# A change to a kernel

A Trainium2 kernel in Tile for eight cores. Each change is traced through the code before it is run; then its result is given, and at the end why.

## The inputs

From the reference program:

~~~python
kernel_name = 'mk_cond_resid_d1_seqx_r2_6301cc'
_drawn_inputs = setup_float32
def setup_float32(seed: int=0):
    np.random.seed(seed)
    _w = jnp.asarray
    def _rec_inputs():
        import jax
        import jax.numpy as jnp
        _rk = jax.random.key(0)
        x = -0.0002928 + 1 * jax.random.normal(jax.random.fold_in(_rk, 1), (8, 512, 512), jnp.float32)
        _lenS = 512 - jax.random.randint(jax.random.fold_in(_rk, 7), (8,), 0, max(1, 512 // 4) + 1, jnp.int32)
        _lenS2 = 512 - jax.random.randint(jax.random.fold_in(_rk, 8), (8,), 0, max(1, 512 // 4) + 1, jnp.int32)
        cond_1024 = 0.0061147 + 1.02565 * jax.random.normal(jax.random.fold_in(_rk, 11), (8, 512), jnp.float32)
        return (x, cond_1024)
    x, cond_1024 = _rec_inputs()
    def _L0_cond_setup():
        import jax, jax.numpy as jnp
        import numpy as np
        D_MODEL = 512
        NUM_HEADS = 16
        HEAD_DIM = D_MODEL // NUM_HEADS
        def _split_heads(t):
            B, S, _ = t.shape
            return t.reshape(B, S, NUM_HEADS, HEAD_DIM).transpose(0, 2, 1, 3)
        key = jax.random.key(0)
        ks = jax.random.split(key, 8)
        B, S = (4, 512)
        scale = 1.0 / np.sqrt(D_MODEL)
        return {'x': jax.random.normal(ks[0], (B, S, D_MODEL), jnp.float32), 'tokens': jax.random.normal(ks[1], (B, 1, D_MODEL), jnp.float32), 'Wq': jax.random.normal(ks[2], (D_MODEL, D_MODEL), jnp.float32) * scale, 'bq': jnp.zeros((D_MODEL,), jnp.float32), 'Wk': jax.random.normal(ks[3], (D_MODEL, D_MODEL), jnp.float32) * scale, 'bk': jnp.zeros((D_MODEL,), jnp.float32), 'Wv': jax.random.normal(ks[4], (D_MODEL, D_MODEL), jnp.float32) * scale, 'bv': jnp.zeros((D_MODEL,), jnp.float32)}
    _L0_cond_all = _L0_cond_setup()
    _L0_cond_in = {k: v for k, v in _L0_cond_all.items() if k in ('Wq', 'bq', 'Wk', 'bk', 'Wv', 'bv')}
    del _L0_cond_all
    return {'x': x, 'cond_1024': cond_1024, 'L0_cond_Wq': _L0_cond_in['Wq'], 'L0_cond_bq': _L0_cond_in['bq'], 'L0_cond_Wk': _L0_cond_in['Wk'], 'L0_cond_bk': _L0_cond_in['bk'], 'L0_cond_Wv': _L0_cond_in['Wv'], 'L0_cond_bv': _L0_cond_in['bv']}
def setup_float32(seed=0):
    import zlib
    import numpy as np
    out = dict(_drawn_inputs(seed))
    spreads = {'L0_cond_bq': (0.0, 0.38), 'L0_cond_bk': (0.0, 0.8), 'L0_cond_bv': (0.0, 0.1)}
    factors = {}
    for name, (base, spread) in spreads.items():
        noise = np.random.default_rng([zlib.crc32(name.encode()), seed]).standard_normal(out[name].shape)
        drawn = base * np.exp(spread * noise) if base else spread * noise
        out[name] = jnp.asarray(drawn.astype(out[name].dtype))
    for name, factor in factors.items():
        out[name] = (out[name] * factor).astype(out[name].dtype)
    return out
def setup_inputs():
    return {k: jnp.asarray(v).astype(jnp.bfloat16) for k, v in setup_float32(0).items()}
~~~

## The kernel

This version passes the check below.

~~~python
import math
import concourse.bass as bass
from concourse import mybir
from concourse.libnrt import (
    PhysicalAddress,
    get_dma_mask_from_physical,
    logical_to_physical_core_id,
)
from concourse.masks import make_identity
BF = mybir.dt.bfloat16
F32 = mybir.dt.float32
ACT = mybir.ActivationFunctionType
ALU = mybir.AluOpType
ENG = mybir.EngineType
R = 8
S = 512
D = 512
H = 16
HD = 32
P = 128
NT = S // P
NG = 4
ARMS = 128
HP = P // 2
HS = S // 2
XW = S + 16
NREC = (NG * NT + 2) * 4
SUM_MIN, SUM_MAX = 1e-30, 1e30
C2 = 2 * P
def input_shard_spec():
    return {}
def _peer(arm, rank):
    lg = arm.logical - arm.logical % 8 + rank
    phys = logical_to_physical_core_id(lg, node_id_4=arm.node_id_4, trn_type="TRN2")
    return PhysicalAddress.from_phys(phys, node_id=arm.node_id_4)
def _mask(arm, src, dst):
    return get_dma_mask_from_physical(_peer(arm, src).phys, _peer(arm, dst).phys)
def kernel(tc, ins, outs):
    nc = tc.nc
    x, cond = ins["x"], ins["cond_1024"]
    wq, wk, wv = ins["L0_cond_Wq"], ins["L0_cond_Wk"], ins["L0_cond_Wv"]
    bq, bv = ins["L0_cond_bq"], ins["L0_cond_bv"]
    ov = outs[0][:, :, :].rearrange("r (t p) d -> p t r d", p=P)
    scale = 1.0 / math.sqrt(HD)
    with (
        tc.sbuf_pool(name="const", bufs=1) as const,
        tc.sbuf_pool(name="work", bufs=3) as work,
        tc.sbuf_pool(name="probs", bufs=1) as probs,
        tc.psum_pool(name="ps_s", bufs=3) as ps_s,
        tc.psum_pool(name="ps_m", bufs=2) as ps_m,
    ):
        recv_a = [const.tile([P, R, 2, C2], BF, name=f"recv_a{k}") for k in range(2)]
        recv_b = [const.tile([P if k < NT - 1 else HP, R, C2], BF, name=f"recv_b{k}") for k in range(NT + 1)]
        xT = const.tile([P, NT, XW], BF, name="xT")
        w0T = [const.tile([P, NT, P], BF, name=f"w0T{k}") for k in range(2)]
        wqT = const.tile([P, NT, D - P], BF, name="wqT")
        wkT = const.tile([P, NT, D - P], BF, name="wkT")
        wvT = const.tile([P, NT, D], BF, name="wvT")
        w0 = const.tile([P, 2, D], BF, name="w0")
        xs = const.tile([P, NT, D], BF, name="xs")
        bvb = const.tile([P, D], BF, name="bvb")
        xb = const.tile([P, NT, D], F32, name="xb")
        xs2 = const.tile([HP, C2], BF, name="xs2")
        xb2 = const.tile([HP, C2], F32, name="xb2")
        bqT = const.tile([P, NT], BF, name="bqT")
        vsb = [const.tile([P, NT, H // 2, HD + 1], BF, name=f"vsb{c}") for c in range(2)]
        ident = const.tile([P, P], BF, name="ident")
        junk = const.tile([P, HS], BF, name="junk")
        dummy = const.tile([P, 1], F32, name="dummy")
        nc.vector.memset(junk[:], 0.0)
        recs = const.tile([P, NREC], F32, name="recs")
        in_range = const.tile([P, NREC], F32, name="in_range")
        flags = const.tile([P, R], F32, name="flags")
        xn = const.tile([P, NT, D], BF, name="xn")
        q_all = const.tile([P, NG, S], BF, name="q_all")
        k_all = const.tile([P, NG, S], BF, name="k_all")
        v_all = const.tile([P, NT, H, HD + 1], BF, name="v_all")
        ones = const.tile([P, 1], F32, name="ones")
        unsafe = const.tile([1, 1], mybir.dt.int32, name="unsafe")
        def piece_a(q):
            return recv_a[q // 2][:, 0, q % 2]
        nc.vector.memset(dummy[:], 0.0)
        with tc.manual_schedule(engines={ENG.SP, ENG.Pool, ENG.Activation}):
            nc.sync.dma_start(w0[:, 1], wk[0:P, :])
            nc.scalar.dma_start(w0[:, 0], wq[0:P, :])
            make_identity(nc, ident[:])
            for arm in tc.SwitchCoreId([ENG.SP, ENG.Pool], n=ARMS):
                me = arm.logical % R
                nc.sync.dma_start_transpose(xT[:, :, HS:S], x[me, 0:HS])
                nc.sync.dma_start_transpose(xT[:, :, 0:HS], x[me, HS:])
                nc.gpsimd.dma_start(
                    xT[:, :, S], cond[me].rearrange("(t p) -> p t", p=P), allow_slow_non_contiguous=True
                )
            nc.scalar.activation(dummy[:], dummy[:], ACT.Exp)
            nc.scalar.dma_start(bqT[:], bq[:].rearrange("(t p) -> p t", p=P), allow_slow_non_contiguous=True)
            nc.sync.dma_start_transpose(wkT[:], wk[P:D, :])
            nc.sync.dma_start_transpose(wqT[:], wq[P:D, :])
            nc.sync.dma_start_transpose(wvT[:], wv[:, :])
            for arm in tc.SwitchCoreId([ENG.SP], n=ARMS):
                me = arm.logical % R
                for t in range(NT):
                    nc.sync.dma_start(xs[:, t], x[me, t * P : (t + 1) * P])
                nc.sync.dma_start(xs2[:], x[me, S - HP :, C2:])
            nc.sync.dma_start(bvb[:], bv[:].partition_broadcast(P))
        nc.vector.memset(recs[HP:, NREC - 16 :], 1.0)
        nc.vector.memset(flags[:], float(NREC))
        nc.vector.memset(ones[:], 1.0)
        for c in range(2):
            nc.vector.memset(vsb[c][:, :, :, HD : HD + 1], 1.0)
        for t in range(NT):
            nc.gpsimd.tensor_tensor(xb[:, t], xs[:, t], bvb[:], op=ALU.add)
        nc.gpsimd.tensor_tensor(xb2[:], xs2[:], bvb[0:HP, C2:], op=ALU.add)
        qT = [const.tile([P, S], BF, name=f"qT{g}") for g in range(NG)]
        kT = [const.tile([P, S], BF, name=f"kT{g}") for g in range(NG)]
        weighed = []
        where = {}
        def w_cols(n, g):
            if g == 0:
                return w0T[n]
            return (wqT, wkT)[n][:, :, (g - 1) * P : g * P]
        def proj(n, g, half):
            w = w_cols(n, g)
            c0, c1 = (0, HS) if half else (HS, S + (n == 0 and g > 0))
            ps = ps_m.tile([P, HS + 1], F32, name="ps", tag="m")
            for kt in range(NT):
                nc.tensor.matmul(ps[:, 0 : c1 - c0], w[:, kt], xT[:, kt, c0:c1], start=kt == 0, stop=kt == NT - 1)
            ts = slice(half * HS, (half + 1) * HS)
            if n == 0:
                bias = qb[:, g : g + 1] if half else ps[:, HS : HS + 1]
                nc.vector.tensor_scalar(
                    qT[g][:, ts],
                    ps[:, 0:HS],
                    bias,
                    None if half else bq2[:, g : g + 1],
                    op0=ALU.add,
                    op1=ALU.bypass if half else ALU.add,
                )
                if not half:
                    nc.vector.tensor_tensor(qb[:, g : g + 1], bias, bq2[:, g : g + 1], op=ALU.add)
            else:
                nc.vector.tensor_copy(kT[g][:, ts], ps[:, 0:HS])
        def first_bias():
            ps = ps_s.tile([P, 1], F32, name="ps", tag="s")
            for c in range(NT):
                nc.tensor.matmul(ps[:], w0T[0][:, c], xT[:, c, S : S + 1], start=c == 0, stop=c == NT - 1)
            nc.vector.tensor_tensor(qb[:, 0:1], ps[:], bq2[:, 0:1], op=ALU.add)
        def first_q(q):
            ps = ps_m.tile([P, P], F32, name="ps", tag="m")
            ts = slice(q * P, (q + 1) * P)
            for c in range(NT):
                nc.tensor.matmul(
                    ps[:], w0T[0][:, c], xT[:, c, HS + ts.start : HS + ts.stop], start=c == 0, stop=c == NT - 1
                )
            if q:
                nc.vector.tensor_scalar(qT[0][:, ts], ps[:], qb[:, 0:1], None, op0=ALU.add)
            else:
                nc.scalar.activation(qT[0][:, ts], ps[:], ACT.Identity, bias=qb[:, 0:1])
        def first_k(kt):
            ps = (ps_s if kt else ps_m).tile([P, P], F32, name="ps", tag="s" if kt else "m")
            for c in range(NT):
                nc.tensor.matmul(
                    ps[:], w0T[1][:, c], xT[:, c, HS + kt * P : HS + (kt + 1) * P], start=c == 0, stop=c == NT - 1
                )
            nc.scalar.copy(kT[0][:, kt * P : (kt + 1) * P], ps[:])
        def first_scores(q, *kts):
            n = len(kts) * P
            sc = [ps_s.tile([P, 2, S], F32, name="s") for _ in range(2)]
            pt = [probs.tile([P, 2, n], BF, name=f"first{q}{kts[0]}_{j}") for j in range(2)]
            for j in range(2):
                for m, kt in enumerate(kts):
                    for b in range(2):
                        r = slice((2 * j + b) * HD, (2 * j + b + 1) * HD)
                        nc.tensor.matmul(
                            sc[j][:, b, m * P : (m + 1) * P],
                            kT[0][r, kt * P : (kt + 1) * P],
                            qT[0][r, q * P : (q + 1) * P],
                            start=True,
                            stop=True,
                            skip_group_check=True,
                        )
                        where[2 * j + b, kt, q, None] = (pt[j], b, m * P)
                nc.scalar.activation(pt[j][:], sc[j][:, :, 0:n], ACT.Exp, scale=scale)
                yield
        def proj_k(g):
            ps = ps_m.tile([P, 2, HS], F32, name="ps", tag="m")
            for kt in range(NT):
                nc.tensor.matmul(
                    ps[:].rearrange("p b c -> p (b c)"),
                    w_cols(1, g)[:, kt],
                    xT[:, kt, 0:S],
                    start=kt == 0,
                    stop=kt == NT - 1,
                )
            for half in range(2):
                nc.vector.tensor_copy(kT[g][:, half * HS : (half + 1) * HS], ps[:, 1 - half])
        def proj_v(c, *tt):
            pv = ps_m.tile([P, len(tt), C2], F32, name="pv", tag="m")
            for u, t in enumerate(tt):
                c0 = (t * P + HS) % S
                for kt in range(NT):
                    nc.tensor.matmul(
                        pv[:, u],
                        xT[:, kt, c0 : c0 + P],
                        wvT[:, kt, c * C2 : (c + 1) * C2],
                        start=kt == 0,
                        stop=kt == NT - 1,
                        skip_group_check=True,
                    )
            nc.vector.tensor_copy(
                vsb[c][:, tt[0] : tt[0] + len(tt), :, 0:HD], pv[:].rearrange("p t (h d) -> p t h d", d=HD)
            )
        lo2, hi2, all4 = (0, 1), (2, 3), (0, 1, 2, 3)
        blocks = [((0,), kts, qts, None) for kts in (lo2, hi2) for qts in (lo2, hi2)]
        for g, qts in ((1, lo2), (1, hi2), (2, lo2), (3, lo2)):
            blocks += [((g,), lo2, qts, None), ((g,), hi2, qts, None)]
        blocks += [((g,), all4, (2,), None) for g in (2, 3)]
        blocks += [((2, 3), all4, (3,), k) for k in (0, 1)]
        def scores(w):
            gs, kts, qts, k = blocks[w]
            lo = qts[0] * P + (k or 0) * HP
            n = len(qts) * P if k is None else HP
            sc = [ps_s.tile([P, 2, S], F32, name="s") for _ in range(2)]
            pt = [probs.tile([P, 2, S], BF, name=f"pt{w}_{j}") for j in range(2)]
            for hs in [range(4)] if w > 1 else [range(2), range(2, 4)]:
                for m, (g, kt) in enumerate((g, kt) for g in gs for kt in kts):
                    for hh in hs:
                        r = slice(hh * HD, (hh + 1) * HD)
                        nc.tensor.matmul(
                            sc[hh // 2][:, hh % 2, m * n : (m + 1) * n],
                            kT[g][r, kt * P : (kt + 1) * P],
                            qT[g][r, lo : lo + n],
                            start=True,
                            stop=True,
                            skip_group_check=True,
                        )
                        for j, q in enumerate(qts):
                            where[4 * g + hh, kt, q, k] = (pt[hh // 2], hh % 2, m * n + j * P)
            for j in range(2):
                last = (w, j) == (len(blocks) - 1, 1)
                for cs in (slice(0, S), slice(S, S + HS), slice(S + HS, 2 * S)) if last else [slice(0, 2 * S)]:
                    dst, src = (a[:].rearrange("p b c -> p (b c)")[:, cs] for a in (pt[j], sc[j]))
                    nc.scalar.activation(dst, src, ACT.Exp, scale=scale)
        def steps(*units, k=None, heads=(0, 1, 2, 3)):
            n = P if k is None else HP
            nh, h0 = len(heads), heads[0]
            if k and (h0 == 0 or units == (15,)):
                end = ps_s.tile([P, 2, S], F32, name="end", tag="s")
                acc = end[0:n, 0, 0 : len(units) * nh * (HD + 1)].rearrange("p (u h d) -> p u h d", h=nh, d=HD + 1)
            else:
                acc = ps_m.tile([n, len(units), nh, HD + 1], F32, name="acc", tag="m")
            for u, i in enumerate(units):
                for hh in heads:
                    for kt in range(NT):
                        pt, b, col = where[i // NT * 4 + hh, kt, i % NT, k]
                        nc.tensor.matmul(
                            acc[:, u, hh - h0],
                            pt[:, b, col : col + n],
                            vsb[i // NT // 2][:, kt, 4 * (i // NT % 2) + hh],
                            start=kt == 0,
                            stop=kt == NT - 1,
                            skip_group_check=True,
                        )
            yield
            c0 = sum(weighed)
            weighed.append(len(units) * nh)
            rec = recs[0:n, c0 : c0 + weighed[-1]].rearrange("p (u h o) -> p u h o", h=nh, o=1)
            nc.vector.reciprocal(rec, acc[:, :, :, HD : HD + 1])
            yield
            if k is not None:
                row, res = recv_b[NT - 1 + k][:, 0], xb2[:] if k else xb[0:HP, NT - 1, C2:]
            if h0 == 3:
                for u, i in enumerate(units):
                    cs = slice((i // NT - 2) * P + h0 * HD, (i // NT - 2) * P + (h0 + 1) * HD)
                    nc.vector.scalar_tensor_tensor(
                        row[:, cs], acc[:, u, 0, 0:HD], rec[:, u, 0], res[:, cs], op0=ALU.mult, op1=ALU.add
                    )
                return
            tmp = work.tile([n, len(units), nh, HD], F32, name="tmp")
            nc.vector.tensor_tensor(
                tmp[:], acc[:, :, :, 0:HD], rec.broadcast_to([n, len(units), nh, HD]), op=ALU.mult
            )
            yield
            if k is not None:
                dst, res = (
                    a.rearrange("p (u c) -> p u c", c=P)[:, :, h0 * HD : (h0 + nh) * HD]
                    for a in (row, res)
                )
                add = nc.gpsimd if k or h0 else nc.vector
                add.tensor_tensor(dst, tmp[:].rearrange("p u h d -> p u (h d)"), res, op=ALU.add)
                return
            for u, i in enumerate(units):
                g, q = divmod(i, NT)
                cs = slice((g % 2) * P, (g % 2 + 1) * P)
                dst = piece_a(q) if g < 2 else recv_b[q][:, 0]
                add = nc.vector if g == 3 else nc.gpsimd
                add.tensor_tensor(
                    dst[:, cs], tmp[:, u].rearrange("p h d -> p (h d)"), xb[:, q, g * P : (g + 1) * P], op=ALU.add
                )
        def weigh(*units):
            for _ in steps(*units):
                pass
        qb = const.tile([P, NG], F32, name="qb")
        bq2 = const.tile([P, NG], F32, name="bq2")
        with tc.collective(replica_groups=[list(range(R))], shared_outs=[t[:] for t in recv_a + recv_b + [flags]], sems=9) as cc:
            done = cc.sems[7]
            def exchange(*pieces):
                for arm in tc.SwitchCoreId([ENG.Pool, ENG.SP], n=ARMS):
                    me = arm.logical % R
                    if me == 0 and pieces[0][0] == 0:
                        cc.wait_entry_barrier(synchronizes=[t[:] for t in recv_a + recv_b + [flags]])
                    for slot, buf, stores in pieces:
                        if me:
                            to = _peer(arm, 0)
                            cc.remote_dma(
                                buf(me),
                                buf(0),
                                remote_sem=cc.sems[slot],
                                local_sem=done,
                                pid=to.pnc,
                                routing_id=to.rid,
                                dma_engine_mask=_mask(arm, me, 0),
                            )
                        else:
                            n = sum(bin(_mask(arm, r, 0)).count("1") for r in range(1, R))
                            cc.wait_inc(cc.sems[slot], n, acquire=[src for _, src in stores])
                            for dst, src in stores:
                                if dst is None:
                                    continue
                                nc.sync.dma_start(dst, src)
            def send_a(k):
                exchange(
                    (
                        k,
                        lambda r: recv_a[k][:, r].rearrange("p t c -> p (t c)"),
                        [(ov[:, 2 * k + t, :, 0:C2], recv_a[k][:, :, t]) for t in range(2)],
                    )
                )
            def send_b(q):
                exchange((2 + q, lambda r: recv_b[q][:, r], [(ov[:, q, :, C2:D], recv_b[q][:])]))
            def send_b3(j):
                b = recv_b[NT - 1 + j]
                n = HP // (1 + j)
                parts = [slice(r, r + n) for r in range(0, HP, n)]
                exchange(
                    (
                        NT + 1 + j,
                        lambda r: b[:, r],
                        [(ov[j * HP + rs.start : j * HP + rs.stop, NT - 1, :, C2:D], b[rs]) for rs in parts],
                    )
                )
            with tc.manual_schedule(engines={ENG.PE, ENG.Activation, ENG.DVE}):
                def spin(n):
                    warm = ps_m.tile([P, HS], F32, name="warm", tag="m")
                    for j in range(4 * n):
                        cs = slice(j % 4 * HP, (j % 4 + 1) * HP)
                        nc.tensor.matmul(warm[:, cs], junk[:, 0:P], junk[:, cs], start=True, stop=True)
                def go(*parts):
                    for part in parts:
                        next(part, None)
                f0, f1, f2 = first_scores(0, 0), first_scores(0, 1), first_scores(1, 0, 1)
                spin(10)
                for n in (1, 0):
                    tp = ps_s.tile([P, NT, P], BF, name="tp", tag="s")
                    for kt in range(NT):
                        nc.tensor.transpose(tp[:, kt], w0[:, n, kt * P : (kt + 1) * P], ident[:])
                    nc.vector.tensor_copy(w0T[n][:], tp[:])
                nc.vector.tensor_scalar(bq2[:], bqT[:], 2.0, None, op0=ALU.mult)
                spin(2)
                first_k(0)
                first_bias()
                first_q(0)
                first_k(1)
                first_q(1)
                go(f0, f0, f1)
                proj(0, 0, 1)
                go(f1, f2, f2)
                plan = [
                    [(proj, 1, 0, 1), (proj, 0, 1, 0)],
                    [(proj, 1, 1, 0), (proj, 0, 1, 1)],
                    [(proj, 1, 1, 1), (proj_v, 0, 0, 1)],
                    [(proj_v, 0, 2), (proj_v, 0, 3)],
                    [(proj_k, 2), (proj, 0, 2, 0)],
                    [(weigh, 0, 1), (proj, 0, 2, 1)],
                    [(weigh, 4, 5), (send_a, 0), (proj, 1, 3, 0)],
                    [(weigh, 2, 3), (proj, 0, 3, 0)],
                    [(weigh, 6, 7), (send_a, 1), (proj, 1, 3, 1)],
                    [(proj_v, 1, 0), (proj_v, 1, 1)],
                    [(proj_v, 1, 2, 3), (proj, 0, 3, 1)],
                    [(weigh, 8, 12), (send_b, 0), (spin, 3)],
                    [(weigh, 9, 13), (send_b, 1), (spin, 3)],
                    [(weigh, 10, 14), (send_b, 2), (spin, 3)],
                    [],
                ]
                for w, fill in enumerate(plan):
                    scores(w + 1)
                    for f, *a in fill:
                        f(*a)
                p0, p1 = (steps(11, 15, k=0, heads=hs) for hs in (lo2, hi2))
                p2, p3 = (steps(11, 15, k=1, heads=hs) for hs in (lo2, (2,)))
                p4, p5 = (steps(i, k=1, heads=(3,)) for i in (11, 15))
                go(p0, p1, p0, p0, p1, p0, p1, p1)
                send_b3(0)
                go(p2, p3, p4, p5, p2, p2, p3, p4, p5, p2, p3, p3, p4, p5)
                send_b3(1)
            nc.vector.tensor_scalar(in_range[:], recs[:], 1.0 / SUM_MAX, 1.0 / SUM_MIN, op0=ALU.max, op1=ALU.min)
            nc.vector.scalar_tensor_tensor(
                in_range[:], in_range[:], 1.0, recs[:], op0=ALU.mult, op1=ALU.is_equal, accum_out=flags[:, 0:1]
            )
            exchange((8, lambda r: flags[:, r : r + 1], [(None, flags[:])]))
            for arm in tc.SwitchCoreId([ENG.Pool], n=ARMS):
                me = arm.logical % R
                if me:
                    cc.wait_inc(
                        done,
                        8 * bin(_mask(arm, me, 0)).count("1"),
                        acquire_for_writing=[t[:, 0] for t in recv_a + recv_b],
                        block_collective=True,
                    )
        total = ps_m.tile([1, R], F32, name="total", tag="m")
        nc.tensor.matmul(total[:], ones[:], flags[:], start=True, stop=True)
        count = work.tile([1, 1], F32, name="count")
        nc.vector.tensor_reduce(count[:], total[:], axis=mybir.AxisListType.X, op=ALU.add)
        nc.vector.tensor_scalar(unsafe[:], count[:], float(R * P * NREC), None, op0=ALU.not_equal)
        redo = nc.values_load(unsafe[0:1, 0:1], min_val=0, max_val=1)
        with tc.If(redo > 0):
            nc.gpsimd.memset(v_all[:, :, :, HD : HD + 1], 1.0)
            with tc.For_i(0, R, 1) as b:
                nc.gpsimd.dma_start(xn[:], x[bass.ds(b, 1)].rearrange("o (t p) d -> p (o t) d", p=P))
                nc.gpsimd.dma_start(
                    xT[:, :, S : S + 1],
                    cond[bass.ds(b, 1)].rearrange("o (t p) -> p t o", p=P),
                    allow_slow_non_contiguous=True,
                )
                with tc.For_i(0, NT, 1) as t:
                    ts = bass.ds(t * P, P)
                    xt = ps_m.tile([P, NT, P], BF, name="xt", tag="m")
                    for kt in range(NT):
                        nc.tensor.transpose(xt[:, kt], xn[:, bass.ds(t, 1), kt * P : (kt + 1) * P], ident[:])
                    nc.vector.tensor_copy(xT[:, :, ts], xt[:])
                    va = ps_m.tile([P, D], F32, name="va", tag="m")
                    for kt in range(NT):
                        nc.tensor.matmul(va[:], xT[:, kt, ts], wvT[:, kt], start=kt == 0, stop=kt == NT - 1)
                    nc.vector.tensor_copy(
                        v_all[:, bass.ds(t, 1), :, 0:HD], va[:].rearrange("p (o h d) -> p o h d", o=1, d=HD)
                    )
                def slow_proj(weights, gs):
                    pb = ps_m.tile([P, 1], F32, name="pb", tag="m")
                    for kt in range(NT):
                        nc.tensor.matmul(
                            pb[:], weights(0, kt), xT[:, kt, S : S + 1], start=kt == 0, stop=kt == NT - 1
                        )
                    nc.vector.tensor_tensor(qb[:, 0:1], bq2[:, gs], pb[:], op=ALU.add)
                    for n in range(2):
                        ps = ps_m.tile([P, S], F32, name="ps", tag="m")
                        for kt in range(NT):
                            nc.tensor.matmul(
                                ps[:], weights(n, kt), xT[:, kt, 0:S], start=kt == 0, stop=kt == NT - 1
                            )
                        dst = (q_all, k_all)[n][:, gs].rearrange("p o c -> p (o c)")
                        if n == 0:
                            nc.vector.tensor_scalar(dst, ps[:], qb[:, 0:1], None, op0=ALU.add)
                        else:
                            nc.vector.tensor_copy(dst, ps[:])
                slow_proj(lambda n, kt: w0T[n][:, kt], slice(0, 1))
                with tc.For_i(0, NG - 1, 1) as j:
                    slow_proj(lambda n, kt: (wqT, wkT)[n][:, kt, bass.ds(j * P, P)], bass.ds(j + 1, 1))
                with tc.For_i(0, NT, 1) as q, tc.For_i(0, NG, 1) as g:
                    row = work.tile([P, P], BF, name="row")
                    res = work.tile([P, P], F32, name="res")
                    gs, g1, q1 = bass.ds(g * P, P), bass.ds(g, 1), bass.ds(q, 1)
                    nc.vector.tensor_tensor(res[:], xn[:, q1, gs], bvb[:, gs], op=ALU.add)
                    for hh in range(4):
                        r = slice(hh * HD, (hh + 1) * HD)
                        sc = ps_s.tile([P, S], F32, name="sc", tag="s")
                        qh = work.tile([HD, P], BF, name="qh")
                        kh = work.tile([HD, S], BF, name="kh")
                        nc.vector.tensor_copy(qh[:], q_all[r, g1, bass.ds(q * P, P)].rearrange("p o c -> p (o c)"))
                        nc.gpsimd.tensor_copy(kh[:], k_all[r, g1, :].rearrange("p o c -> p (o c)"))
                        nc.tensor.matmul(sc[:], qh[:], kh[:], start=True, stop=True)
                        peak = work.tile([P, 1], F32, name="peak")
                        nc.vector.tensor_reduce(peak[:], sc[:], axis=mybir.AxisListType.X, op=ALU.max)
                        nc.vector.tensor_scalar(peak[:], peak[:], -scale, None, op0=ALU.mult)
                        pr = work.tile([P, S], BF, name="pr")
                        nc.scalar.activation(pr[:], sc[:], ACT.Exp, bias=peak[:], scale=scale)
                        prt = ps_m.tile([P, NT, P], BF, name="prt", tag="m")
                        for kt in range(NT):
                            nc.tensor.transpose(prt[:, kt], pr[:, kt * P : (kt + 1) * P], ident[:])
                        prs = work.tile([P, NT, P], BF, name="prs")
                        nc.vector.tensor_copy(prs[:], prt[:])
                        av = ps_m.tile([P, HD + 1], F32, name="av", tag="m")
                        for kt in range(NT):
                            nc.tensor.matmul(
                                av[:], prs[:, kt], v_all[:, kt, bass.ds(g * 4 + hh, 1)], start=kt == 0, stop=kt == NT - 1
                            )
                        inv = work.tile([P, 1], F32, name="inv")
                        nc.vector.reciprocal(inv[:], av[:, HD : HD + 1])
                        nc.vector.scalar_tensor_tensor(
                            row[:, r], av[:, 0:HD], inv[:], res[:, r], op0=ALU.mult, op1=ALU.add
                        )
                    nc.gpsimd.dma_start(
                        outs[0][bass.ds(b, 1), bass.ds(q * P, P), gs].rearrange("o p d -> p (o d)"), row[:]
                    )
~~~

## The check

Each version is built for the chip and then run in the instruction-level simulator with its race detector on. The run must end, and the outputs must be finite and agree with the reference within bounds. A version can fail by a data race, a semaphore race, a deadlock, NaN or inf, wrong values, a read of memory that it has not written, or a refusal by the build. The simulator fills memory that was never written with NaN and refuses most reads of bytes that still belong to an earlier tile. Tile gives a tile its slot at its first write; tiles of one tag take their slots in the order in which the code first writes them, while other ready work may be reordered; a deadlock over slots is found when the kernel is built.

## Change 1, to the kernel above

~~~diff
--- before.py
+++ after.py
@@ -98,8 +98,8 @@
             nc.sync.dma_start_transpose(wvT[:], wv[:, :])
             for arm in tc.SwitchCoreId([ENG.SP], n=ARMS):
                 me = arm.logical % R
-                for t in range(NT):
-                    nc.sync.dma_start(xs[:, t], x[me, t * P : (t + 1) * P])
+                for t in range(0, NT, 2):
+                    nc.sync.dma_start(xs[:, t : t + 2], x[me, t * P : (t + 2) * P].rearrange("(t p) d -> p t d", p=P))
                 nc.sync.dma_start(xs2[:], x[me, S - HP :, C2:])
             nc.sync.dma_start(bvb[:], bv[:].partition_broadcast(P))
         nc.vector.memset(recs[HP:, NREC - 16 :], 1.0)
@@ -301,15 +301,22 @@
                 pass
         qb = const.tile([P, NG], F32, name="qb")
         bq2 = const.tile([P, NG], F32, name="bq2")
-        with tc.collective(replica_groups=[list(range(R))], shared_outs=[t[:] for t in recv_a + recv_b + [flags]], sems=9) as cc:
-            done = cc.sems[7]
-            def exchange(*pieces):
-                for arm in tc.SwitchCoreId([ENG.Pool, ENG.SP], n=ARMS):
+        with tc.collective(replica_groups=[list(range(R))], shared_outs=[t[:] for t in recv_a + recv_b + [flags]], sems=10) as cc:
+            done = cc.sems[9]
+            everyone = range(R)
+            def exchange(buf, *parts, engines=(ENG.SP,)):
+                for arm in tc.SwitchCoreId([ENG.Pool, *engines], n=ARMS):
                     me = arm.logical % R
-                    if me == 0 and pieces[0][0] == 0:
+                    if me == 0 and parts[0][0] == 0:
                         cc.wait_entry_barrier(synchronizes=[t[:] for t in recv_a + recv_b + [flags]])
-                    for slot, buf, stores in pieces:
-                        if me:
+                    for slot, ranks, stores in parts:
+                        if me == 0:
+                            n = sum(bin(_mask(arm, r, 0)).count("1") for r in ranks if r)
+                            first = max(ranks[0], 1)
+                            cc.wait_inc(cc.sems[slot], n, acquire=[buf(slice(first, ranks[-1] + 1))])
+                            for eng, dst, src in stores:
+                                eng.dma_start(dst, src)
+                        elif me in ranks:
                             to = _peer(arm, 0)
                             cc.remote_dma(
                                 buf(me),
@@ -320,33 +327,33 @@
                                 routing_id=to.rid,
                                 dma_engine_mask=_mask(arm, me, 0),
                             )
-                        else:
-                            n = sum(bin(_mask(arm, r, 0)).count("1") for r in range(1, R))
-                            cc.wait_inc(cc.sems[slot], n, acquire=[src for _, src in stores])
-                            for dst, src in stores:
-                                if dst is None:
-                                    continue
-                                nc.sync.dma_start(dst, src)
             def send_a(k):
                 exchange(
-                    (
-                        k,
-                        lambda r: recv_a[k][:, r].rearrange("p t c -> p (t c)"),
-                        [(ov[:, 2 * k + t, :, 0:C2], recv_a[k][:, :, t]) for t in range(2)],
-                    )
+                    lambda r: recv_a[k][:, r].rearrange("p t c -> p (t c)" if isinstance(r, int) else "p r t c -> p r (t c)"),
+                    (k, everyone, [(nc.sync, ov[:, 2 * k + t, :, 0:C2], recv_a[k][:, :, t]) for t in range(2)]),
                 )
             def send_b(q):
-                exchange((2 + q, lambda r: recv_b[q][:, r], [(ov[:, q, :, C2:D], recv_b[q][:])]))
+                exchange(
+                    lambda r: recv_b[q][:, r],
+                    (2 + q, everyone, [(nc.sync, ov[:, q, :, C2:D], recv_b[q][:])]),
+                )
             def send_b3(j):
                 b = recv_b[NT - 1 + j]
-                n = HP // (1 + j)
-                parts = [slice(r, r + n) for r in range(0, HP, n)]
+                def stores(eng, ranks, *cuts):
+                    rs = slice(ranks[0], ranks[-1] + 1)
+                    return [
+                        (eng, ov[j * HP + lo : j * HP + hi, NT - 1, rs, C2:D], b[lo:hi, rs])
+                        for lo, hi in zip((0, *cuts), (*cuts, HP))
+                    ]
+                if j == 0:
+                    exchange(lambda r: b[:, r], (5, everyone, stores(nc.sync, everyone, HP // 2)))
+                    return
+                near, far = everyone[: R // 2], everyone[R // 2 :]
                 exchange(
-                    (
-                        NT + 1 + j,
-                        lambda r: b[:, r],
-                        [(ov[j * HP + rs.start : j * HP + rs.stop, NT - 1, :, C2:D], b[rs]) for rs in parts],
-                    )
+                    lambda r: b[:, r],
+                    (6, near, stores(nc.scalar, near)),
+                    (7, far, stores(nc.sync, far, HP // 2)),
+                    engines=(ENG.SP, ENG.Activation),
                 )
             with tc.manual_schedule(engines={ENG.PE, ENG.Activation, ENG.DVE}):
                 def spin(n):
@@ -406,13 +413,13 @@
             nc.vector.scalar_tensor_tensor(
                 in_range[:], in_range[:], 1.0, recs[:], op0=ALU.mult, op1=ALU.is_equal, accum_out=flags[:, 0:1]
             )
-            exchange((8, lambda r: flags[:, r : r + 1], [(None, flags[:])]))
+            exchange(lambda r: flags[:, r : r + 1] if isinstance(r, int) else flags[:, r], (8, everyone, []))
             for arm in tc.SwitchCoreId([ENG.Pool], n=ARMS):
                 me = arm.logical % R
                 if me:
                     cc.wait_inc(
                         done,
-                        8 * bin(_mask(arm, me, 0)).count("1"),
+    8 * bin(_mask(arm, me, 0)).count("1"),
                         acquire_for_writing=[t[:, 0] for t in recv_a + recv_b],
                         block_collective=True,
                     )
~~~

### Trace

1. Hunks, in order.
- Load of `xs`: four SP DMAs become two, each filling `xs[:, t : t + 2]`.
- `sems=9` becomes 10, and `done` moves from `sems[7]` to `sems[9]`.
- `exchange` takes `buf`, parts `(slot, ranks, stores)` and `engines`. On rank 0 the wait acquires `buf(slice(first, ranks[-1] + 1))`, and stores name their engine.
- `send_a`, `send_b`: same slots 0-4, new argument form.
- `send_b3`: j=0 uses slot 5 with its store cut at row 32. j=1 is split by rank into slots 6 and 7, and part of its stores goes to the Activation queue.
- The flags exchange stays on slot 8 with no stores. One line is re-indented inside parentheses.

2. `xs`. `range(0, NT, 2)` gives t=0 and t=2. At t=0 the source `x[me, 0:256]` is [256, 512]; `"(t p) d -> p t d"` with p=128 gives [128, 2, 512], and `xs[:, 0:2]` is [128, 2, 512]. At t=2 rows 256..511 go to `xs[:, 2:4]`. Row t*128+p lands at `xs[p, t]`, as before. The readers `xb[:, t] = xs[:, t] + bvb` are ordered by Tile behind whichever DMA covers t. All four blocks are written, in bf16 without a cast, so SP is a legal issuer. Closed.

3. Semaphore indices. The slots in use are 0, 1 (`send_a`), 2, 3, 4 (`send_b` for q=0..2), 5, 6, 7 (`send_b3`) and 8 (flags), with `done` at 9. Ten are declared and none is shared. Could an increment for one wait satisfy another? Each slot is waited on once by rank 0, and every `remote_sem` is `cc.sems[slot]` of its own part. No overlap.

4. Counts on slots 6 and 7. `everyone[: 4]` is `range(0, 4)` and `everyone[4:]` is `range(4, 8)`. Slot 6: `for r in ranks if r` sums the masks of ranks 1, 2, 3, and the senders that pass `elif me in ranks` are ranks 1, 2, 3. Slot 7: the sum is over 4..7 and the senders are 4..7. For `everyone`, the sum covers 1..7, the old total. Each wait asks for every increment of its slot, so no partial value meets it. The Trainium skill's DMA page warns that an intermediate value does not tell which bytes have landed; here only the full value is used.

5. `done`. Is the factor 8 still right now that there are nine parts? Rank 2 sends slots 0, 1, 2, 3, 4, 5, 6, 8, which is eight. Rank 5 sends slots 0, 1, 2, 3, 4, 5, 7, 8, also eight. The wait for `8 * bin(_mask(arm, me, 0)).count("1")` therefore needs all local completions and is reachable. The odd indentation is legal inside the open parenthesis.

6. Destination and source of the remote copy. `buf(me), buf(0)` remain: `me` is an int, so `recv_a[k][:, r]` is [128, 2, 256], rearranged to [128, 512] on both sides. For flags, `flags[:, r : r + 1]` is [128, 1]. In the acquire, r is a slice: `recv_a[k][:, 1:8]` is [128, 7, 2, 256] and takes the `"p r t c -> p r (t c)"` form, while `flags[:, 1:8]` is [128, 7]. The string matches the rank in each case.

7. The acquire no longer covers row 0 on rank 0. Who orders the stores' reads of row 0? Rank 0 receives only into `buf(me)` with `me` from 1 to 7, so row 0 never has a remote writer. Its writers are local: the `tensor_tensor` and `scalar_tensor_tensor` results into `piece_a(q)` or `recv_b[q][:, 0]`. All are traced before the matching send, so the store DMA has an ordinary read-after-write dependency on them. For `recv_b[4]`, p2 and p3 write heads 0-2 on Pool and p4, p5 write head 3 on DVE; `go(...)` lists p2 and p3 four times each, and p4, p5 three times each. `steps` for k=1 and h0=0 yields after the matmuls, after the reciprocal and after `tmp`, then adds: four calls. The h0=3 path yields twice and writes on its third call. All row 0 writes are traced before `send_b3(1)`. Closed for this buffer.

8. The remaining rows. For slot 6, `first = max(0, 1) = 1` and the acquire is `b[:, 1:4]`; the stores read `b[0:64, 0:4]`, which is row 0 plus acquired rows. For slot 7 the acquire is `b[:, 4:8]` and the stores read `b[0:32, 4:8]` and `b[32:64, 4:8]`. For slots 0-5 the acquire is rows 1..7. Every remotely written row that is read is acquired by a wait placed earlier in the arm. For flags, `flags[:, 1:8]` is acquired before the `total` matmul, and column 0 comes from `accum_out=flags[:, 0:1]`; on other ranks the memset supplies columns 1..7. Nothing is read unwritten.

9. Store shapes. With no cuts, `zip((0,), (64,))` gives (0, 64); with cut 32 it gives (0, 32) and (32, 64). For j=1 near, `ov[64:128, 3, 0:4, 256:512]` is [64, 4, 256], equal to `b[0:64, 0:4]`. Far gives [32, 4, 256] twice, ranks 4..7. For j=0 rows 0..31 and 32..63 are written for all eight ranks. Together block t=3 is covered once per element, so the Activation and SP DMAs running at once write disjoint DRAM.

10. Activation as issuer. A plain copy without a cast from ACT is HWDGE, which the Trainium skill's DMA page allows for SP and ACT. Could ACT order cause a hang? ACT is in the `manual_schedule` set, so its switch stays where it is written, after the last exp of `scores(15)`. Everything that steps p0-p5 need from ACT lies ahead of the switch. The near store then waits for slot 6, met by ranks 1-3; those ranks' sends wait on their own row 0, and their ACT arm holds no store. Rank 0's wait blocks no sender. The next activation on ACT is inside `tc.If(redo > 0)`.

11. If the slot 7 acquire were ordered after the near store's read, that would be only a delay: the near store depends on slot 6 and not on slot 7. If slot 7 arrives first, its value simply stays. How the builder places a wait among three switched engines is not printed; the acquired region is what ties each store to its wait.

12. Entry barrier. `parts[0][0] == 0` holds only for `send_a(0)`, as before, and the `synchronizes` list is unchanged. The flags memset precedes it in the code, and remote flags arrive on slot 8 much later.

13. Weighing. Counts, shapes and coverage all close. The riskiest new access is the Activation-queue read of `b[0:64, 0:4]`, whose row 0 is outside the acquire. It is closed by the local writers traced in step 7 and by `acquire=[buf(slice(first, ranks[-1] + 1))]` for rows 1-3. The remaining doubt is the builder's handling of Activation inside the switch. The forecast is a pass.

Verdict before the run: it passes the check (chance of passing: 85 in 100).

### Result

The version passed the check.

## Why change 1 passed

A near version failed with a semaphore race:

~~~text
concourse.bass_interp.WorkerRaceCondition: Worker process crashed during simulation: 2 (exit code 1), 3 (exit code 1), 4 (exit code 1)
Worker 2 raised bass_rust.SemaphoreRace: PE (I-12423) waits for semaphore $109 collective_8_88 >= 80, which can be met by Pool (I-1344) (incremented it to 16), Pool (I-1637) (incremented it to 32), Pool (I-1919) (incremented it to 48), Pool (I-2137) (incremented it to 64), Pool (I-2371) (incremented it to 80) and also by Pool (I-1637) (incremented it to 32), Pool (I-1919) (incremented it to 48), Pool (I-2137) (incremented it to 64), Pool (I-2371) (incremented it to 80), Pool (I-2612) (incremented it to 96): on hardware the wait may pass after either.
[cut]
~~~

From that version to this one:

~~~diff
--- before.py
+++ after.py
@@ -302,6 +302,6 @@
         qb = const.tile([P, NG], F32, name="qb")
         bq2 = const.tile([P, NG], F32, name="bq2")
-        with tc.collective(replica_groups=[list(range(R))], shared_outs=[t[:] for t in recv_a + recv_b + [flags]], sems=9) as cc:
-            done = cc.sems[8]
+        with tc.collective(replica_groups=[list(range(R))], shared_outs=[t[:] for t in recv_a + recv_b + [flags]], sems=10) as cc:
+            done = cc.sems[9]
             everyone = range(R)
             def exchange(buf, *parts, engines=(ENG.SP,)):
@@ -420,5 +420,5 @@
                     cc.wait_inc(
                         done,
-                        8 * bin(_mask(arm, me, 0)).count("1"),
+    8 * bin(_mask(arm, me, 0)).count("1"),
                         acquire_for_writing=[t[:, 0] for t in recv_a + recv_b],
                         block_collective=True,
~~~

The place that could most easily break is the completion semaphore. Splitting `send_b3(1)` takes slots 6 and 7, so slot 7, which held `done` in the earlier kernel, is no longer free. Slots 0 to 8 are now all parts, because the flags exchange uses `(8, everyone, [])`. The line that keeps it right is `done = cc.sems[9]` with `sems=10`.

The near version had `done = cc.sems[8]`. Each sender's `local_sem=done` then counted on the very semaphore that the flags arm announces with `cc.wait_inc(cc.sems[slot], n, ...)`. That wait only declares a count, and a reader after the join waits for the largest count over the arms, on every rank. The PE reader that fits is the `total` matmul on `flags` (likely; the message gives only PE (I-12423)). On worker 2 the wait for >= 80 could be met by the Pool completions up to 80 or by a later set that starts at 32 and ends at 96.

The rule, from the code and the message: a semaphore that a count is awaited on must not also take another stream's increments, unless each increment that the wait did not count is ordered after the wait or after the increments that it counted. Here slot 8 takes only flags arrivals on rank 0 and the join's padding on the other ranks, and the local completions go to `done`. The second hunk's indentation is inert.

On a chip. No chip run of this version is shown, and a pass in the simulator leaves that open.

The trace in hindsight. The forecast was right. Step 3 decided it: parts on slots 0 to 8, `done` at 9, ten declared. The recount agrees: 0, 1; 2, 3, 4; 5; 6, 7; 8. Step 5's eight sends per rank also holds, since each non-zero rank takes exactly one of slots 6 and 7. Step 11 left open how the builder places the waits; the pass closes that doubt for the checker. Step 13 put the greatest risk on the Activation read, while the near version's failure lay in the semaphore that step 3 cleared.

To carry over. When an exchange is split into more parts, list every semaphore index the parts use and check that the local completion semaphore is none of them, or that the increments each wait did not count are ordered after that wait or after the increments that it counted. Include the slot of a final exchange that a reader after the join waits on.
